# A change to a kernel

A Trainium2 kernel in raw Bass. Each change is traced through the code before it is run; then its result is given, and at the end why.

## The inputs

From the reference program:

~~~python
kernel_name = 'mk_metaformer_d1_conv_nchw128_r2_7d71d3'
_drawn_inputs = setup_inputs
def setup_inputs(seed: int=0):
    np.random.seed(seed)
    _w = jnp.asarray
    def _rec_inputs():
        import jax
        import jax.numpy as jnp
        _gk = jax.random.key(seed)
        x = 7.22e-05 + 1 * jax.random.normal(jax.random.fold_in(_gk, 1), (16, 64, 32, 32), jnp.float32)
        return x
    x = _rec_inputs()
    def _L0_conv_setup():
        import jax, jax.numpy as jnp
        import numpy as np
        from jax import lax
        def _conv2d_nchw(x, w, pad_h):
            return lax.conv_general_dilated(x, w, window_strides=(1, 1), padding=((pad_h, pad_h), (0, 0)), dimension_numbers=('NCHW', 'OIHW', 'NCHW'))
        key = jax.random.key(seed)
        ks = jax.random.split(key, 7)
        B, C, S, W = (16, 64, 32, 32)
        NH = 64
        return {'image': jax.random.normal(ks[0], (B, C, S, W), dtype=jnp.float32), 'w_itos': jax.random.normal(ks[1], (4 * NH, C, 3, 1), dtype=jnp.float32) * 0.05, 'b_itos': jax.random.normal(ks[2], (4 * NH,), dtype=jnp.float32) * 0.05, 'w_stos': jax.random.normal(ks[3], (4 * NH, NH, 3, 1), dtype=jnp.float32) * 0.05, 'b_stos': jax.random.normal(ks[4], (4 * NH,), dtype=jnp.float32) * 0.05, 'h0': jax.random.normal(ks[5], (NH, W, 1), dtype=jnp.float32), 'c0': jax.random.normal(ks[6], (NH, W, 1), dtype=jnp.float32)}
    _L0_conv_all = _L0_conv_setup()
    _L0_conv_in = {k: v for k, v in _L0_conv_all.items() if k in ('w_itos', 'b_itos', 'w_stos', 'b_stos', 'h0', 'c0')}
    del _L0_conv_all
    def _L0_ffn_setup():
        import jax, jax.numpy as jnp
        import numpy as np
        B, S, D, E, H, O, K = (256, 1024, 64, 32, 256, 64, 8)
        key = jax.random.key(seed)
        k0, k1, k2, k3 = jax.random.split(key, 4)
        x = jax.random.normal(k0, (B, S, D), dtype=jnp.float32)
        gate_w = jax.random.normal(k1, (E, D), dtype=jnp.float32) * (1.0 / np.sqrt(D))
        gate_b = jnp.zeros((E,), dtype=jnp.float32)
        weight1 = jax.random.uniform(k2, (E, D + 1, H), dtype=jnp.float32, minval=-1.0, maxval=1.0) * (1.0 / np.sqrt(D + 1))
        weight2 = jax.random.uniform(k3, (E, H + 1, O), dtype=jnp.float32, minval=-1.0, maxval=1.0) * (1.0 / np.sqrt(H + 1))
        return {'x': x, 'gate_w': gate_w, 'gate_b': gate_b, 'weight1': weight1, 'weight2': weight2}
    _L0_ffn_all = _L0_ffn_setup()
    _L0_ffn_in = {k: v for k, v in _L0_ffn_all.items() if k in ('gate_w', 'gate_b', 'weight1', 'weight2')}
    del _L0_ffn_all
    return {'x': x, 'L0_conv_w_itos': _L0_conv_in['w_itos'], 'L0_conv_b_itos': _L0_conv_in['b_itos'], 'L0_conv_w_stos': _L0_conv_in['w_stos'], 'L0_conv_b_stos': _L0_conv_in['b_stos'], 'L0_conv_h0': _L0_conv_in['h0'], 'L0_conv_c0': _L0_conv_in['c0'], 'L0_ffn_gate_w': _L0_ffn_in['gate_w'], 'L0_ffn_gate_b': _L0_ffn_in['gate_b'], 'L0_ffn_weight1': _L0_ffn_in['weight1'], 'L0_ffn_weight2': _L0_ffn_in['weight2']}
def setup_inputs(seed=0):
    import zlib
    import numpy as np
    out = dict(_drawn_inputs(seed))
    spreads = {'L0_ffn_gate_b': (0.0, 0.1)}
    factors = {'L0_conv_b_stos': 3.137,
     'L0_ffn_gate_w': 8.0,
     'L0_ffn_weight1': 8.0,
     'L0_ffn_weight2': 8.0}
    for name, (base, spread) in spreads.items():
        noise = np.random.default_rng([zlib.crc32(name.encode()), seed]).standard_normal(out[name].shape)
        drawn = base * np.exp(spread * noise) if base else spread * noise
        out[name] = jnp.asarray(drawn.astype(out[name].dtype))
    for name, factor in factors.items():
        out[name] = (out[name] * factor).astype(out[name].dtype)
    return out
~~~

## The kernel

This version passes the check below. Parts that the changes do not touch are left out, as marked.

~~~python
from contextlib import ExitStack
import concourse.bass as bass
from concourse import mybir
F32 = mybir.dt.float32
F16 = mybir.dt.float16
ACT = mybir.ActivationFunctionType
ALU = mybir.AluOpType
AX = mybir.AxisListType
B, C, S, W = 16, 64, 32, 32
E, K, H = 32, 8, 256
NB = B // 2
COLS = NB * W
RT = 4
TOK = RT * W
NT = S // RT
NG = NB // 2
QUAD = 4
GATES = 4 * C
GATE_ORDER = (3, 2, 0, 1)
PAD = W + 2
W_STACKS = ((0, 0, 0), (0, 1, 1), (1, 0, 0), (1, 1, 1), (1, 2, 2), (0, 0, 1), (1, 0, 1))
X_PARTS, H_PARTS, X_PAIR, H_PAIR = (0, 1), (2, 3, 4), 5, 6
EPS_CONV, EPS_FFN = 1e-6, 1e-5
DMA = 16
BN = 6
X_LOADS = ((0, 1), (1, 2), (2, 4), (4, 8))
AHEAD = 3
class Tile:
    def __init__(self, n, half, par):
        self.n, self.half, self.par = n, half, par
    def shift(self, d):
        p = self.par + d
        return Tile(self.n + d, self.half + p // 2, p % 2)
def known(v):
    return isinstance(v, int)
def wait(eng, sem, value):
    if not known(value) or value > 0:
        eng.wait_ge(sem, value)
def metaformer(nc, x, w_itos, b_itos, w_stos, b_stos, h0, c0, gate_w, gate_b, w1, w2, out, scratch0, scratch1):
    ctx = ExitStack()
    with ctx:
        def sb(name, shape, dt=F32):
            return ctx.enter_context(nc.sbuf_tensor(name, shape, dt))
        def sem(name):
            return ctx.enter_context(nc.semaphore(name))
        ident = sb("ident", [128, 128])
# ... lines 47 to 59 left out
        w2s = sb("w2s", [128, 2, E, C])
        b2_rows = sb("b2_rows", [E, C])
        b2 = sb("b2", [C, E])
# ... lines 63 to 80 left out
        h32 = sb("h32", [128, 2, COLS])
        cell = sb("cell", [128, 2, COLS])
        fc = sb("fc", [128, COLS])
        ig = sb("ig", [128, COLS])
        x1t = sb("x1t", [128, 2, NB, TOK])
        xtok = sb("xtok", [128, NT, B, C])
        st1 = sb("st1", [128, B, BN])
        v1 = sb("v1", [128, 4, B])
        r1 = sb("r1", [128, B])
        r1t = sb("r1t", [B, TOK])
        rfs = sb("rfs", [128, NT, B])
        rbf = sb("rbf", [128, NG, TOK])
        lgr = sb("lgr", [128, NG, TOK])
        lg = sb("lg", [128, NG, NT, TOK])
        top = sb("top", [128, NG, K])
        top_e = sb("top_e", [128, NG, K])
# ... lines 97 to 99 left out
        rsum = sb("rsum", [128, NG])
        pooled = sg_o[:, :].rearrange("p (g c) -> p g c", c=C)
        pmean = sb("pmean", [128, NG])
        mask = sb("mask", [128, 2])
        rmask = sb("rmask", [128, NG, 2])
        tail_room = x_stks[:, :, :, :, :].rearrange("p a b c k -> p (a b c k)").bitcast(F32)
        unpicked = [tail_room[:, NT * TOK * p:NT * TOK * p + NT * TOK] for p in range(2)]
        y = tail_room[:, 2 * NT * TOK:].rearrange("p (a k) -> p a k", a=2)
        hid = xtok[:, 0:2, :, :].rearrange("p a b c -> p (a b c)").rearrange("p (q h) -> p q h", h=H)
        hid_t = rb_xr[:, :, :].rearrange("p a (q k j) -> p (a q) k j", k=2, j=128)
        pool_t = w_stack[0:C + 1, :, :, :].rearrange("p a n k -> p (a n k)")[:, 0:2 * B * E] \
            .rearrange("p (e i) -> p e i", e=E)
        o_t = h32[0:C, :, :].rearrange("p a (i e) -> p (a i) e", e=E)
        o_blk = cell[:, :, :].rearrange("p a (g h c) -> p (a g) h c", h=2, c=C)
        pick_t = x1t[:, :, :, :]
        psum = [ctx.enter_context(nc.psum_tensor(f"ps{i}", [128, 512], F32)) for i in range(8)]
        ps_of, ps_ig = psum[0:2], psum[2:4]
        ps_t = psum[4:6]
        ps_lg, ps_r = psum[6], psum[7]
        PICK_BANKS = psum[4:6] + psum[0:2]
        HID_BANKS = psum[0:2] + psum[4:6]
        HT_BANKS = psum[2:4] + psum[6:8]
        Y_BANKS = psum
        s_const = sem("s_const")
        s_const2 = sem("s_const2")
        s_wld = sem("s_wld")
        s_wld2 = sem("s_wld2")
        s_mask = sem("s_mask")
# ... lines 128 to 131 left out
        s_lgr = sem("s_lgr")
        s_rsum = sem("s_rsum")
# ... lines 134 to 169 left out
        s_x1f = sem("s_x1f")
        s_ft = sem("s_ft")
        s_xtok = sem("s_xtok")
        s_bn1 = sem("s_bn1")
        s_fin1 = sem("s_fin1")
        s_r1 = sem("s_r1")
        s_rfs = sem("s_rfs")
        s_r1t = sem("s_r1t")
        s_r1c = sem("s_r1c")
        s_scr1 = sem("s_scr1")
        s_rbf = sem("s_rbf")
        s_lg = sem("s_lg")
        s_lgm = sem("s_lgm")
        s_top = sem("s_top")
        s_sub = sem("s_sub")
        s_exp = sem("s_exp")
        s_tope = sem("s_tope")
        s_unp = sem("s_unp")
        s_pick = sem("s_pick")
        s_pt = sem("s_pt")
        s_ptm = sem("s_ptm")
        s_pool = sem("s_pool")
# ... lines 192 to 197 left out
        s_hte = sem("s_hte")
        s_o = sem("s_o")
        s_oe = sem("s_oe")
        s_ot = sem("s_ot")
        s_ob = sem("s_ob")
        s_y = sem("s_y")
        s_ye = sem("s_ye")
        s_out = [sem(f"s_out{p}") for p in range(2)]
        x_cm = x.rearrange("(a b) c s w -> a c b (s w)", a=2)
        out_cm = out.rearrange("(a b) c s w -> a c b (s w)", a=2)
        NSTK = 6
        def half(h):
            return slice(C * h, C * h + C)
        def hi_rows(h):
            return slice(C * h, C * h + C)
        def lo_rows(h):
            return slice(C * (1 - h), C * (1 - h) + C)
        block = ctx.enter_context(nc.Block())
        @block.sync
        def _(q):
            def load_x_in(t):
                q.wait_ge(s_p0t, 2 * t.n)
                for h in range(2):
                    q.dma_start(x_in[half(h), :, :], x_cm[h, :, :, bass.ds(t.n * TOK, TOK)]).then_inc(s_xin, DMA)
            def store_r0(t):
                q.wait_ge(s_r0c, t.n)
                q.dma_start(scratch0[t.par], r0t[:, t.par, :]).then_inc(s_scr0, DMA)
            def spread_r0(t):
                q.wait_ge(s_scr0, DMA * t.n)
                for h in range(2):
                    q.dma_start(rb[half(h), :, :], scratch0[t.par].rearrange("(b h) t -> h b t", h=2)[h]
                                .partition_broadcast(C)).then_inc(s_rb, DMA)
            def stack_x(t):
                for h in range(2):
                    q.wait_ge(s_xhi, 2 * t.n + h + 1)
                    hi = x_parts[t.par][h][hi_rows(h), :, :]
                    pair, below = x_pair[t.par][h], x_pair[1 - t.par][h]
                    q.dma_start(pair[0:C, 1:RT, :], hi[:, 0:RT - 1, :]).then_inc(s_stk, DMA)
                    q.dma_start(pair[C:2 * C, :, :], hi).then_inc(s_stk, DMA)
                    q.dma_start(below[0:C, 0:1, :], hi[:, RT - 1:RT, :]).then_inc(s_stk, DMA)
            def spread_r1(t):
                q.wait_ge(s_r1c, t.n + 1)
                q.dma_start(scratch1[:, :], r1t[:, :]).then_inc(s_scr1, DMA)
                q.wait_ge(s_scr1, DMA * (t.n + 1))
                r_g = scratch1.rearrange("(g q) t -> q g t", q=QUAD)
                for k in range(QUAD):
                    q.dma_start(rbf[E * k:E * k + E, :, :], r_g[k].partition_broadcast(E)).then_inc(s_rbf, DMA)
            def keep_x1(t):
                q.wait_ge(s_x1, RT * (t.n + 1))
                q.dma_start(xc[:, :, bass.ds(t.n, 1), :], x1t[:, t.par, :, :].unsqueeze(2)).then_inc(s_x1f, DMA)
            def phase(t, first=False, left=AHEAD):
                if not first and left >= AHEAD:
                    load_x_in(t.shift(AHEAD))
                if not first:
                    keep_x1(t.shift(-1))
                if left > 0:
                    stack_x(t.shift(1))
                if left > 1:
                    store_r0(t.shift(2))
                    spread_r0(t.shift(2))
                if not first:
                    spread_r1(t.shift(-1))
            t0, t7 = Tile(0, 0, 0), Tile(NT - 1, (NT - 1) // 2, 1)
            def load_x(k):
                a, b = X_LOADS[k]
                for h in range(2):
                    q.dma_start(xc[half(h), :, a:b, :], x_cm[h, :, :, a * TOK:b * TOK]
                                .rearrange("c b (n t) -> c b n t", t=TOK)).then_inc(s_x[k], DMA)
# ... lines 266 to 295 left out
            for left in (2, 1, 0):
                phase(t7.shift(-left), left=left)
            keep_x1(t7)
            spread_r1(t7)
            q.dma_start(w1s[:, :, :], w1.rearrange("e k h -> k e h")).then_inc(s_w12, DMA)
            for k in range(2):
                q.dma_start(w2s[:, k, :, :], w2[:, 128 * k:128 * k + 128, :].rearrange("e k o -> k e o")) \
                    .then_inc(s_w12, DMA)
            for b in range(NB):
                q.wait_ge(s_ye, 2 * b + 2)
                for h in range(2):
                    q.dma_start(out_cm[h, :, b, :], y[half(h), b % 2, :]).then_inc(s_out[b % 2], DMA)
            for p in range(2):
                q.wait_ge(s_out[p], DMA * NB)
        @block.gpsimd
        def _(p):
            p.memset(gw_rows[:, :], 0.0).then_inc(s_zero, 1)
            p.memset(ident[:, :], 0.0).then_inc(s_const, 1)
            p.wait_ge(s_const, 1)
            p.affine_select(out=ident[:, :], in_=ident[:, :], compare_op=ALU.not_equal, fill=1.0,
# ... lines 316 to 325 left out
            def rsqrt0(t):
                p.wait_ge(s_fin0, 5 * (t.n + 1))
                if known(t.n) and t.n == 2:
                    p.wait_ge(s_xs, 2)
                elif not known(t.n) or t.n > 2:
                    p.wait_ge(s_r0t, t.n - 2)
                p.tensor_tensor(r0[:, t.par, :], v0[:, t.par, 1, :], pow_exp[:, :], ALU.pow).then_inc(s_r0, 1)
            def rsqrt1(t):
                p.wait_ge(s_fin1, 5 * (t.n + 1))
                p.tensor_tensor(r1[:, :], v1[:, 1, :], pow_exp[:, :], ALU.pow).then_inc(s_r1, 1)
            def residual(t, i):
                n = RT * t.n + i
                p.wait_ge(s_h32, n + 1)
                rows = slice(W * i, W * i + W)
                p.tensor_tensor(x1t[:, t.par, :, rows].unsqueeze(2), xc[:, :, bass.ds(t.n, 1), rows],
                                h32[:, i % 2, :].rearrange("p (b w) -> p b w", w=W).unsqueeze(2), ALU.add) \
                    .then_inc(s_x1, 1)
            def scale_logits(t):
                p.wait_ge(s_lgr, t.n + 1)
                p.wait_ge(s_rbf, QUAD * DMA * (t.n + 1))
                p.tensor_tensor(lg[:, :, bass.ds(t.n, 1), :], lgr[:, :, :].unsqueeze(2), rbf[:, :, :].unsqueeze(2),
                                ALU.mult).then_inc(s_lgm, 1)
# ... lines 348 to 355 left out
            def lo_of_x(t):
                p.wait_ge(s_xhi, 2 * t.n + 1)
                p.tensor_tensor(x_parts[t.par][0][lo_rows(0), :, :],
                                xr[half(0), :, :, :].rearrange("p s b w -> p s (b w)"),
                                x_parts[t.par][0][hi_rows(0), :, :], ALU.subtract).then_inc(s_xlo[0], 1)
            def phase(t, first=False, left=AHEAD):
                residual(t, 0)
                if left > 0:
                    scale_rows(t.shift(1), t.n)
                residual(t, 1)
                if not first:
                    rsqrt1(t.shift(-1))
                if left > 0:
                    if first:
                        p.wait_ge(s_x1, 2)
                    else:
                        p.wait_ge(s_r1, t.n)
                    lo_of_x(t.shift(1))
                    p.wait_ge(s_xlo[0], t.n + 2)
                residual(t, 2)
                residual(t, 3)
                if left >= AHEAD:
                    rsqrt0(t.shift(AHEAD))
                if not first:
                    p.wait_ge(s_x1f, DMA * t.n)
                    scale_logits(t.shift(-1))
            t0, t7 = Tile(0, 0, 0), Tile(NT - 1, (NT - 1) // 2, 1)
# ... lines 383 to 396 left out
            for left in (2, 1, 0):
                phase(t7.shift(-left), left=left)
            rsqrt1(t7)
            scale_logits(t7)
        @block.scalar
        def _(a):
            def hi_of_x0():
                for h in range(2):
                    for k in range(2):
                        a.wait_ge(s_xst, k + 1)
                        ins = a.activation(x_parts[0][h][hi_rows(h), :, 4 * W * k:4 * W * k + 4 * W]
                                           .rearrange("p s (b w) -> p s b w", w=W),
                                           ps_t[k][half(h), :].rearrange("p (b s w) -> p s b w", s=RT, w=W), ACT.Copy)
                    ins.then_inc(s_xhi, 1)
            def hi_of_x(t):
                a.wait_ge(s_conv, RT * t.n - 3)
                for h in range(2):
                    a.wait_ge(s_xr, t.n)
                    a.activation(x_parts[t.par][h][hi_rows(h), :, :],
                                 xr[half(h), :, :, :].rearrange("p s b w -> p s (b w)"), ACT.Copy).then_inc(s_xhi, 1)
            def hi_part(n, slot, par):
                for h in range(2):
                    a.activation(h_stk[par][h][hi_rows(h), :, 1:W + 1],
                                 h32[half(h), slot, :].rearrange("p (b w) -> p b w", w=W), ACT.Copy) \
                        .then_inc(s_hhi, 1)
# ... lines 422 to 437 left out
            def keep_tokens(t):
                for k in range(2):
                    a.wait_ge(s_ft, 2 * t.n + k + 1)
                    a.activation(xtok[:, bass.ds(t.n, 1), 8 * k:8 * k + 8, :].rearrange("p t b c -> p t (b c)"),
                                 ps_t[k][:, :].unsqueeze(1), ACT.Copy).then_inc(s_xtok, 1)
            def keep_logits(t):
                a.wait_ge(s_lg, t.n + 1)
                a.activation(lgr[:, :, :].rearrange("p g t -> p (g t)"), ps_lg[:, :], ACT.Copy).then_inc(s_lgr, 1)
            def phase(t, first=False, left=AHEAD):
                step(t, 0, between=None if first else t.shift(-1))
                step(t, 1)
                if left > 0:
                    hi_of_x(t.shift(1))
                step(t, 2)
                if not first:
                    keep_logits(t.shift(-1))
                step(t, 3)
# ... lines 455 to 471 left out
            keep_tokens(t7)
            a.wait_ge(s_lgm, NT - 1)
            keep_logits(t7)
            for g in range(NG):
                a.wait_ge(s_sub, 2 * g + 2)
                tokens = lg[:, g, :, :].rearrange("p t k -> p (t k)")
                a.activation(tokens, tokens, ACT.Exp, bias=gb_sub[:, g:g + 1], accum_out=esum[:, g:g + 1]) \
                    .then_inc(s_exp, 1)
                a.activation(top_e[:, g, :], top[:, g, :], ACT.Exp, bias=gb_sub[:, g:g + 1]).then_inc(s_exp, 1)
            a.wait_ge(s_po, 1)
            a.wait_ge(s_const2, 2)
            a.activation(pool_t[0:C, :, 0:B], psum[3][0:C, :].rearrange("p (i e) -> p e i", e=E), ACT.Copy) \
                .then_inc(s_pot, 1)
            for k in range(4):
                a.wait_ge(s_hid, k + 1)
                a.activation(hid[:, 2 * k:2 * k + 2, :].rearrange("p q h -> p (q h)"), HID_BANKS[k][:, :], ACT.Gelu) \
                    .then_inc(s_gelu, 1)
        @block.vector
        def _(v):
            def variances(t, st, var, s_bn, count, s_fin, eps):
                v.wait_ge(s_bn, count)
                v.tensor_tensor(var[:, 0, :], st[:, :, 1], st[:, :, 4], ALU.subtract).then_inc(s_fin, 1)
                v.tensor_scalar(var[:, 1, :], st[:, :, 2], 1.0 / C, eps, ALU.mult, ALU.add).then_inc(s_fin, 1)
                v.wait_ge(s_fin, 5 * t.n + 2)
                v.scalar_tensor_tensor(var[:, 2, :], var[:, 0, :], 0.25, var[:, 0, :], ALU.mult, ALU.mult) \
                    .then_inc(s_fin, 1)
                v.scalar_tensor_tensor(var[:, 3, :], st[:, :, 5], 1.0 / C, var[:, 1, :], ALU.mult, ALU.add) \
                    .then_inc(s_fin, 1)
                v.wait_ge(s_fin, 5 * t.n + 4)
                v.tensor_tensor(var[:, 1, :], var[:, 2, :], var[:, 3, :], ALU.add).then_inc(s_fin, 1)
            def stats0(t, banks):
                for k in range(2):
                    if k == 0 and (not known(t.n) or t.n > 1):
                        v.wait_ge(s_r0, t.n - 1)
                    v.wait_ge(s_p0t, 2 * t.n + k + 1)
                    for b in range(8):
                        ins = v.bn_stats(st0[:, t.par, 8 * k + b, :], banks[k][:, C * b:C * b + C])
                    ins.then_inc(s_bn0, 1)
            def variances0(t):
                variances(t, st0[:, t.par, :, :], v0[:, t.par, :, :], s_bn0, 2 * t.n + 2, s_fin0, EPS_CONV)
            def scale_tokens0():
                v.wait_ge(s_r0, 1)
                for k in range(2):
                    v.tensor_tensor(xtok[:, 0, 8 * k:8 * k + 8, :], ps_t[k][:, :].rearrange("p (b c) -> p b c", c=C),
                                    r0[:, 0, 8 * k:8 * k + 8].unsqueeze(2).to_broadcast([128, 8, C]), ALU.mult) \
                        .then_inc(s_xs, 1)
            def keep_r0t(t):
                v.wait_ge(s_r0t, t.n)
                if not known(t.n) or t.n > 2:
                    v.wait_ge(s_scr0, DMA * (t.n - 2))
                v.tensor_copy(r0t[:, t.par, :], ps_r[0:B, 0:TOK]).then_inc(s_r0c, 1)
# ... lines 523 to 532 left out
            def lo_of_x(t):
                v.wait_ge(s_xhi, 2 * t.n + 2)
                v.tensor_tensor(x_parts[t.par][1][lo_rows(1), :, :],
                                xr[half(1), :, :, :].rearrange("p s b w -> p s (b w)"),
                                x_parts[t.par][1][hi_rows(1), :, :], ALU.subtract).then_inc(s_xlo[1], 1)
# ... lines 538 to 561 left out
            def stats1(t):
                v.wait_ge(s_xtok, 2 * t.n + 2)
                for b in range(B):
                    ins = v.bn_stats(st1[:, b, :], xtok[:, bass.ds(t.n, 1), b, :].rearrange("p t c -> p (t c)"))
                ins.then_inc(s_bn1, 1)
                variances(t, st1, v1, s_bn1, t.n + 1, s_fin1, EPS_FFN)
            def keep_r1(t):
                v.wait_ge(s_r1, t.n + 1)
                v.tensor_copy(rfs[:, bass.ds(t.n, 1), :], r1[:, :].unsqueeze(1)).then_inc(s_rfs, 1)
                v.wait_ge(s_r1t, t.n + 1)
                v.tensor_copy(r1t[:, :], ps_r[0:B, 0:TOK]).then_inc(s_r1c, 1)
            def phase(t, first=False, left=AHEAD):
                ahead = t.shift(AHEAD)
                for i in range(RT):
                    step(t, i)
                    if i == 1 and left > 1:
                        keep_r0t(t.shift(2))
                    if i == 0 and not first:
                        stats1(t.shift(-1))
                    if i == 1 and left >= AHEAD:
                        stats0(ahead, ps_t)
                    if i == 2 and not first:
                        keep_r1(t.shift(-1))
                    if i == 2 and left > 0:
                        lo_of_x(t.shift(1))
                    if i == 3 and left >= AHEAD:
                        variances0(ahead)
            t0, t7 = Tile(0, 0, 0), Tile(NT - 1, (NT - 1) // 2, 1)
            for k in range(QUAD):
                for h in range(2):
                    v.memset(mask[E * k:E * k + E, h:h + 1], float(k % 2 == h)).then_inc(s_mask, 1)
            for t, banks in ((t0, ps_t), (t0.shift(1), psum[6:8])):
                stats0(t, banks)
                variances0(t)
            scale_tokens0()
            v.wait_ge(s_wld, 4 * DMA)
            for m in range(2):
                v.tensor_reduce(w_mean[:, m, :], w_rows[:, m, 0, :].rearrange("p (c k) -> p k c", k=3)[:, 0:2, :],
                                AX.X, ALU.add).then_inc(s_wstep, 1)
            v.wait_ge(s_wstep, 2)
            v.tensor_scalar(w_mean[:, :, :], w_mean[:, :, :], 1.0 / C, None, ALU.mult).then_inc(s_wstep, 1)
# ... lines 603 to 641 left out
            for left in (2, 1, 0):
                phase(t7.shift(-left), left=left)
            stats1(t7)
            keep_r1(t7)
            def tokens(g):
                return lg[:, g, :, :].rearrange("p t k -> p (t k)")
            def best(g):
                v.max(top[:, g, :], tokens(g)).then_inc(s_top, 1)
                v.wait_ge(s_top, g + 1)
                v.tensor_tensor(gb_max[:, g:g + 1], top[:, g, 0:1], gbias[:, :], ALU.add).then_inc(s_sub, 1)
                v.wait_ge(s_sub, 2 * g + 1)
                v.tensor_tensor(gb_sub[:, g:g + 1], gbias[:, :], gb_max[:, g:g + 1], ALU.subtract).then_inc(s_sub, 1)
            def pick(g):
                v.wait_ge(s_exp, 2 * g + 2)
                wait(v, s_pick, g - 1)
                v.match_replace(unpicked[g % 2], top_e[:, g, :], tokens(g), 0.0).then_inc(s_unp, 1)
                v.reciprocal(rsum[:, g:g + 1], esum[:, g:g + 1]).then_inc(s_rsum, 1)
                v.wait_ge(s_unp, g + 1)
                v.tensor_tensor(tokens(g), tokens(g), unpicked[g % 2], ALU.subtract).then_inc(s_pick, 1)
            def keep_picks(g):
                wait(v, s_pool, g - 1)
                for k in range(2):
                    v.wait_ge(s_pt, 2 * g + k + 1)
                    scale = rfs[:, 4 * k:4 * k + 4, QUAD * g:QUAD * g + QUAD].unsqueeze(3) \
                        .to_broadcast([128, 4, QUAD, E])
                    v.tensor_tensor(pick_t[:, g % 2, 4 * k:4 * k + 4, :].rearrange("p t (q e) -> p t q e", e=E),
                                    PICK_BANKS[2 * (g % 2) + k][:, :].rearrange("p (t q e) -> p t q e", q=QUAD, e=E),
                                    scale, ALU.mult).then_inc(s_ptm, 1)
            v.wait_ge(s_lgm, NT)
            v.wait_ge(s_x1f, DMA * NT)
            best(0)
            best(1)
            pick(0)
            best(2)
            pick(1)
            keep_picks(0)
            best(3)
            pick(2)
            keep_picks(1)
            pick(3)
            keep_picks(2)
            keep_picks(3)
            v.wait_ge(s_pool, NG)
            v.wait_ge(s_rsum, NG)
            v.tensor_tensor(pooled[:, :, :], psum[2][:, 0:NG * C].rearrange("p (g c) -> p g c", c=C),
                            rsum[:, :].unsqueeze(2).to_broadcast([128, NG, C]), ALU.mult).then_inc(s_pe, 1)
            v.wait_ge(s_mask, 2 * QUAD)
            v.tensor_tensor(rmask[:, :, :], rsum[:, :].unsqueeze(2).to_broadcast([128, NG, 2]),
                            mask[:, :].unsqueeze(1).to_broadcast([128, NG, 2]), ALU.mult).then_inc(s_rsum, 1)
            v.wait_ge(s_pe, 1)
            v.tensor_reduce(pmean[:, :], pooled[:, :, :], AX.X, ALU.add).then_inc(s_pe, 1)
            v.wait_ge(s_pe, 2)
            v.scalar_tensor_tensor(pooled[:, :, :], pmean[:, :].unsqueeze(2).to_broadcast([128, NG, C]), -1.0 / C,
                                   pooled[:, :, :], ALU.mult, ALU.add).then_inc(s_pe, 1)
            for k in range(4):
                v.wait_ge(s_ht, k + 1)
                v.tensor_copy(hid_t[:, 2 * k:2 * k + 2, :, :].rearrange("p q k j -> p (q k j)"), HT_BANKS[k][:, :]) \
                    .then_inc(s_hte, 1)
            v.wait_ge(s_o, 1)
            v.tensor_tensor(o_t[:, :, :], psum[0][0:C, :].rearrange("p (e i) -> p i e", i=B),
                            b2[:, :].unsqueeze(1).to_broadcast([C, B, E]), ALU.add).then_inc(s_oe, 1)
            v.wait_ge(s_ot, 1)
            v.wait_ge(s_rsum, NG + 1)
            v.tensor_tensor(o_blk[:, :, :, :],
                            psum[1][:, 0:NG * C].rearrange("p (g c) -> p g c", c=C).unsqueeze(2)
                            .to_broadcast([128, NG, 2, C]),
                            rmask[:, :, :].unsqueeze(3).to_broadcast([128, NG, 2, C]), ALU.mult).then_inc(s_ob, 1)
            for n in range(2 * NB):
                b, k = n // 2, n % 2
                v.wait_ge(s_y, n + 1)
                if b >= 2 and k == 0:
                    v.wait_ge(s_out[b % 2], 2 * DMA * (b // 2))
                v.tensor_tensor(y[:, b % 2, 512 * k:512 * k + 512], Y_BANKS[n % 8][:, :],
                                xc[:, b, 4 * k:4 * k + 4, :].rearrange("p t k -> p (t k)"), ALU.add).then_inc(s_ye, 1)
        @block.tensor
        def _(pe):
            def turn(out_, in_, rows):
                return pe.transpose(out_, in_, ident[0:rows, 0:rows])
            def conv_rows(t, i):
# ... lines 721 to 758 left out
            def turn_in(banks, image):
                for k in range(2):
                    for b in range(4):
                        ins = turn(banks[k][:, 128 * b:128 * b + 128], image(4 * k + b), 128)
                    ins.then_inc(s_p0t, 1)
            def turn_r0(t):
                pe.wait_ge(s_r0, t.n + 1)
                turn(ps_r[0:B, 0:TOK], r0[:, t.par, :], 128).then_inc(s_r0t, 1)
            def turn_x1(t):
                pe.wait_ge(s_x1, RT * (t.n + 1))
                for k in range(2):
                    for b in range(4):
                        ins = turn(ps_t[k][:, 128 * b:128 * b + 128], x1t[:, t.par, 4 * k + b, :], 128)
                    ins.then_inc(s_ft, 1)
            def logits(t):
                for g in range(NG):
                    for j in range(2):
                        ins = pe.matmul(ps_lg[C * j:C * j + C, TOK * g:TOK * g + TOK], gw[:, :],
                                        x1t[:, t.par, 2 * g + j, :], start=g == 0, stop=g == NG - 1)
                ins.then_inc(s_lg, 1)
            def turn_r1(t):
                pe.wait_ge(s_r1, t.n + 1)
                turn(ps_r[0:B, 0:TOK], r1[:, :], 128).then_inc(s_r1t, 1)
            def phase(t, first=False, left=AHEAD):
                for i in range(RT):
                    conv_state(t, i, between=None if first or i else t.shift(-1))
                    if i == 1 and left >= AHEAD:
                        if first:
                            pe.wait_ge(s_bn0, 2 * AHEAD)
                            turn_in(ps_t, lambda b: xc[:, b, AHEAD, :])
                        else:
                            pe.wait_ge(s_xtok, 2 * t.n)
                            pe.wait_ge(s_xin, 2 * DMA * t.n)
                            turn_in(ps_t, lambda b: x_in[:, b, :])
                    if i == 1 and not first:
                        logits(t.shift(-1))
                    if i < RT - 1:
                        conv_rows(t, i + 1)
                    elif left > 0:
                        conv_rows(t.shift(1), 0)
                    if i == 0 and left > 1:
                        turn_r0(t.shift(2))
                    if i == 2 and not first:
                        if left > 1:
                            pe.wait_ge(s_r0c, t.n + 2)
                        turn_r1(t.shift(-1))
# ... lines 805 to 839 left out
                phase(t7.shift(-left), left=left)
            turn_x1(t7)
            logits(t7)
            turn_r1(t7)
            def turn_picks(g):
                pe.wait_ge(s_pick, g + 1)
                wait(pe, s_ptm, 2 * (g - 1))
                for k in range(2):
                    for m in range(4):
                        ins = turn(PICK_BANKS[2 * (g % 2) + k][:, 128 * m:128 * m + 128], lg[:, g, 4 * k + m, :], 128)
                    ins.then_inc(s_pt, 1)
            def pool(g):
                pe.wait_ge(s_ptm, 2 * g + 2)
                for m in range(NT):
                    for k in range(QUAD):
                        ins = pe.matmul(psum[2][E * k:E * k + E, C * g:C * g + C], pick_t[:, g % 2, m, E * k:E * k + E],
                                        xtok[:, m, QUAD * g + k, :], start=g + m == 0,
                                        stop=g == NG - 1 and m == NT - 1)
                ins.then_inc(s_pool, 1)
            turn_picks(0)
            for g in range(NG):
# ... lines 861 to 879 left out
                    ins = turn(HT_BANKS[k][:, 128 * m:128 * m + 128],
                               hid[:, 2 * k + m // 2, 128 * (m % 2):128 * (m % 2) + 128], 128)
                ins.then_inc(s_ht, 1)
            for e in range(E):
                if e % 8 == 0:
                    pe.wait_ge(s_hte, e // 8 + 1)
                for k in range(2):
                    ins = pe.matmul(psum[0][0:C, B * e:B * e + B], w2s[:, k, e, :],
                                    hid_t[:, e // QUAD, k, E * (e % QUAD):E * (e % QUAD) + B],
                                    start=e + k == 0, stop=e == E - 1 and k == 1)
            ins.then_inc(s_o, 1)
            pe.wait_ge(s_oe, 1)
            for g in range(NG):
                ins = turn(psum[1][:, C * g:C * g + C],
                           o_t[:, QUAD * g:QUAD * g + QUAD, :].rearrange("p i e -> p (i e)"), C)
            ins.then_inc(s_ot, 1)
            pe.wait_ge(s_ob, 1)
            for n in range(2 * NB):
                b, k = n // 2, n % 2
                g, j = b // 2, b % 2
                if n >= 8 and k == 0:
                    pe.wait_ge(s_ye, n - 6)
                pe.matmul(Y_BANKS[n % 8][:, :], o_blk[C * j:C * j + C, g, :, :].rearrange("p h c -> p (h c)"),
                          lg[C * j:C * j + C, g, 4 * k:4 * k + 4, :].rearrange("p t k -> p (t k)"),
                          start=True, stop=True).then_inc(s_y, 1)
_INS = ["x", "L0_conv_w_itos", "L0_conv_b_itos", "L0_conv_w_stos", "L0_conv_b_stos", "L0_conv_h0", "L0_conv_c0",
        "L0_ffn_gate_w", "L0_ffn_gate_b", "L0_ffn_weight1", "L0_ffn_weight2"]
def kernel(**inputs):
# ... lines 908 to 912 left out
    for name in _INS:
        a = np.ascontiguousarray(inputs[name])
        arrays[f"in_{name}"] = a
        args.append(nc.dram_tensor(f"in_{name}", a.shape, F32, kind="ExternalInput").ap())
    args.append(nc.dram_tensor("out", (B, C, S, W), F32, kind="ExternalOutput").ap())
    args.append(nc.dram_tensor("scratch0", (2, B, TOK), F32, kind="Internal").ap())
    args.append(nc.dram_tensor("scratch1", (B, TOK), F32, kind="Internal").ap())
# ... lines 920 to 923 left out
~~~

## The check

Each version is built for the chip and then run in the instruction-level simulator with its race detector on. The run must end, and the outputs must be finite and agree with the reference within bounds. A version can fail by a data race, a semaphore race, a deadlock, NaN or inf, wrong values, a read of memory that it has not written, or a refusal by the build. The simulator fills memory that was never written with NaN and refuses most reads of bytes that still belong to an earlier tile. The race detector takes semaphore waits and drains, with what follows from them, as order. Queue order serves between TensorE's matmuls and transposes, except in the row-tile case below; on another engine it does not order a compute instruction's write after an earlier compute instruction's read, whatever the distance. It also counts as data races, when nothing orders them, two engines on one PSUM bank and 32-partition quadrant, reads included; two matmuls from different row tiles of one tiling mode into one bank and quadrant; and two Pool instructions in which different Q7 cores both read or both write the same 16 partitions, the cores being counted from each operand's start partition. A wait on an engine's compute instruction covers its earlier compute instructions. Most reads of SBUF or PSUM bytes last written under another tensor's name are refused, padding included.

## Change 1, to the kernel above

~~~diff
--- before.py
+++ after.py
@@ -21,6 +21,7 @@
 W_STACKS = ((0, 0, 0), (0, 1, 1), (1, 0, 0), (1, 1, 1), (1, 2, 2), (0, 0, 1), (1, 0, 1))
 X_PARTS, H_PARTS, X_PAIR, H_PAIR = (0, 1), (2, 3, 4), 5, 6
 EPS_CONV, EPS_FFN = 1e-6, 1e-5
+YS = 4
 DMA = 16
 BN = 6
 X_LOADS = ((0, 1), (1, 2), (2, 4), (4, 8))
@@ -88,7 +89,6 @@
         v1 = sb("v1", [128, 4, B])
         r1 = sb("r1", [128, B])
         r1t = sb("r1t", [B, TOK])
-        rfs = sb("rfs", [128, NT, B])
         rbf = sb("rbf", [128, NG, TOK])
         lgr = sb("lgr", [128, NG, TOK])
         lg = sb("lg", [128, NG, NT, TOK])
@@ -100,17 +100,18 @@
         rsum = sb("rsum", [128, NG])
         pooled = sg_o[:, :].rearrange("p (g c) -> p g c", c=C)
         pmean = sb("pmean", [128, NG])
-        mask = sb("mask", [128, 2])
-        rmask = sb("rmask", [128, NG, 2])
+        mask = sb("mask", [128, QUAD])
+        rmask = sb("rmask", [128, NG, QUAD])
         tail_room = x_stks[:, :, :, :, :].rearrange("p a b c k -> p (a b c k)").bitcast(F32)
-        unpicked = [tail_room[:, NT * TOK * p:NT * TOK * p + NT * TOK] for p in range(2)]
-        y = tail_room[:, 2 * NT * TOK:].rearrange("p (a k) -> p a k", a=2)
+        unpicked = [tail_room[:, NT * TOK * g:NT * TOK * g + NT * TOK] for g in range(NG)]
+        y = tail_room.rearrange("p (a k) -> p a k", a=YS)
         hid = xtok[:, 0:2, :, :].rearrange("p a b c -> p (a b c)").rearrange("p (q h) -> p q h", h=H)
         hid_t = rb_xr[:, :, :].rearrange("p a (q k j) -> p (a q) k j", k=2, j=128)
         pool_t = w_stack[0:C + 1, :, :, :].rearrange("p a n k -> p (a n k)")[:, 0:2 * B * E] \
             .rearrange("p (e i) -> p e i", e=E)
-        o_t = h32[0:C, :, :].rearrange("p a (i e) -> p (a i) e", e=E)
-        o_blk = cell[:, :, :].rearrange("p a (g h c) -> p (a g) h c", h=2, c=C)
+        o_img = h32[:, :, :].rearrange("p a k -> p (a k)")
+        o_t = lgr[0:C, :, :].rearrange("p g (i e) -> p (g i) e", e=E)
+        o_blk = x1t[:, 0, :, :].rearrange("p b k -> p (b k)").rearrange("p (g q c) -> p g q c", g=NG, q=QUAD)
         pick_t = x1t[:, :, :, :]
         psum = [ctx.enter_context(nc.psum_tensor(f"ps{i}", [128, 512], F32)) for i in range(8)]
         ps_of, ps_ig = psum[0:2], psum[2:4]
@@ -119,7 +120,9 @@
         PICK_BANKS = psum[4:6] + psum[0:2]
         HID_BANKS = psum[0:2] + psum[4:6]
         HT_BANKS = psum[2:4] + psum[6:8]
-        Y_BANKS = psum
+        OT_BANKS = (psum[1], psum[4])
+        OB_BANK = psum[5]
+        Y_BANKS = psum[6:8] + psum[2:4] + psum[0:2] + psum[4:6]
         s_const = sem("s_const")
         s_const2 = sem("s_const2")
         s_wld = sem("s_wld")
@@ -173,19 +176,21 @@
         s_bn1 = sem("s_bn1")
         s_fin1 = sem("s_fin1")
         s_r1 = sem("s_r1")
-        s_rfs = sem("s_rfs")
+        s_xts = sem("s_xts")
+        s_rb1 = sem("s_rb1")
         s_r1t = sem("s_r1t")
         s_r1c = sem("s_r1c")
         s_scr1 = sem("s_scr1")
         s_rbf = sem("s_rbf")
         s_lg = sem("s_lg")
         s_lgm = sem("s_lgm")
+        s_lgm7 = sem("s_lgm7")
         s_top = sem("s_top")
         s_sub = sem("s_sub")
         s_exp = sem("s_exp")
         s_tope = sem("s_tope")
         s_unp = sem("s_unp")
-        s_pick = sem("s_pick")
+        s_pick = [sem(f"s_pick{g}") for g in range(NG)]
         s_pt = sem("s_pt")
         s_ptm = sem("s_ptm")
         s_pool = sem("s_pool")
@@ -202,7 +207,9 @@
         s_ob = sem("s_ob")
         s_y = sem("s_y")
         s_ye = sem("s_ye")
-        s_out = [sem(f"s_out{p}") for p in range(2)]
+        s_oi = sem("s_oi")
+        s_oie = sem("s_oie")
+        s_out = [sem(f"s_out{p}") for p in range(YS)]
         x_cm = x.rearrange("(a b) c s w -> a c b (s w)", a=2)
         out_cm = out.rearrange("(a b) c s w -> a c b (s w)", a=2)
         NSTK = 6
@@ -296,7 +303,6 @@
             for left in (2, 1, 0):
                 phase(t7.shift(-left), left=left)
             keep_x1(t7)
-            spread_r1(t7)
             q.dma_start(w1s[:, :, :], w1.rearrange("e k h -> k e h")).then_inc(s_w12, DMA)
             for k in range(2):
                 q.dma_start(w2s[:, k, :, :], w2[:, 128 * k:128 * k + 128, :].rearrange("e k o -> k e o")) \
@@ -304,9 +310,9 @@
             for b in range(NB):
                 q.wait_ge(s_ye, 2 * b + 2)
                 for h in range(2):
-                    q.dma_start(out_cm[h, :, b, :], y[half(h), b % 2, :]).then_inc(s_out[b % 2], DMA)
-            for p in range(2):
-                q.wait_ge(s_out[p], DMA * NB)
+                    q.dma_start(out_cm[h, :, b, :], y[half(h), b % YS, :]).then_inc(s_out[b % YS], DMA)
+            for p in range(YS):
+                q.wait_ge(s_out[p], 2 * DMA * NB // YS)
         @block.gpsimd
         def _(p):
             p.memset(gw_rows[:, :], 0.0).then_inc(s_zero, 1)
@@ -333,6 +339,11 @@
             def rsqrt1(t):
                 p.wait_ge(s_fin1, 5 * (t.n + 1))
                 p.tensor_tensor(r1[:, :], v1[:, 1, :], pow_exp[:, :], ALU.pow).then_inc(s_r1, 1)
+            def scale_tokens(t):
+                p.wait_ge(s_r1, t.n + 1)
+                here = xtok[:, bass.ds(t.n, 1), :, :].rearrange("p t b c -> p (t b) c")
+                p.tensor_tensor(here, here, r1[:, :].unsqueeze(2).to_broadcast([128, B, C]), ALU.mult) \
+                    .then_inc(s_xts, 1)
             def residual(t, i):
                 n = RT * t.n + i
                 p.wait_ge(s_h32, n + 1)
@@ -373,6 +384,8 @@
                     lo_of_x(t.shift(1))
                     p.wait_ge(s_xlo[0], t.n + 2)
                 residual(t, 2)
+                if not first:
+                    scale_tokens(t.shift(-1))
                 residual(t, 3)
                 if left >= AHEAD:
                     rsqrt0(t.shift(AHEAD))
@@ -397,7 +410,11 @@
             for left in (2, 1, 0):
                 phase(t7.shift(-left), left=left)
             rsqrt1(t7)
-            scale_logits(t7)
+            scale_tokens(t7)
+            for g in range(NG - 1):
+                p.wait_ge(s_unp, g + 1)
+                tokens = lg[:, g, :, :].rearrange("p t k -> p (t k)")
+                p.tensor_tensor(tokens, tokens, unpicked[g], ALU.subtract).then_inc(s_pick[g], 1)
         @block.scalar
         def _(a):
             def hi_of_x0():
@@ -472,12 +489,28 @@
             keep_tokens(t7)
             a.wait_ge(s_lgm, NT - 1)
             keep_logits(t7)
-            for g in range(NG):
+            def exponentials(g):
                 a.wait_ge(s_sub, 2 * g + 2)
                 tokens = lg[:, g, :, :].rearrange("p t k -> p (t k)")
                 a.activation(tokens, tokens, ACT.Exp, bias=gb_sub[:, g:g + 1], accum_out=esum[:, g:g + 1]) \
                     .then_inc(s_exp, 1)
                 a.activation(top_e[:, g, :], top[:, g, :], ACT.Exp, bias=gb_sub[:, g:g + 1]).then_inc(s_exp, 1)
+            def keep_picks(g):
+                if g == 0:
+                    a.wait_ge(s_x1f, DMA * NT)
+                if g > 1:
+                    a.wait_ge(s_pool, g - 1)
+                for k in range(2):
+                    a.wait_ge(s_pt, 2 * g + k + 1)
+                    a.activation(pick_t[:, g % 2, 4 * k:4 * k + 4, :].rearrange("p t e -> p (t e)"),
+                                 PICK_BANKS[2 * (g % 2) + k][:, :], ACT.Copy).then_inc(s_ptm, 1)
+            exponentials(0)
+            exponentials(1)
+            exponentials(2)
+            keep_picks(0)
+            exponentials(3)
+            for g in range(1, NG):
+                keep_picks(g)
             a.wait_ge(s_po, 1)
             a.wait_ge(s_const2, 2)
             a.activation(pool_t[0:C, :, 0:B], psum[3][0:C, :].rearrange("p (i e) -> p e i", e=E), ACT.Copy) \
@@ -486,6 +519,8 @@
                 a.wait_ge(s_hid, k + 1)
                 a.activation(hid[:, 2 * k:2 * k + 2, :].rearrange("p q h -> p (q h)"), HID_BANKS[k][:, :], ACT.Gelu) \
                     .then_inc(s_gelu, 1)
+            a.wait_ge(s_oi, 1)
+            a.activation(o_img[:, :], psum[0][:, :], ACT.Copy).then_inc(s_oie, 1)
         @block.vector
         def _(v):
             def variances(t, st, var, s_bn, count, s_fin, eps):
@@ -567,7 +602,6 @@
                 variances(t, st1, v1, s_bn1, t.n + 1, s_fin1, EPS_FFN)
             def keep_r1(t):
                 v.wait_ge(s_r1, t.n + 1)
-                v.tensor_copy(rfs[:, bass.ds(t.n, 1), :], r1[:, :].unsqueeze(1)).then_inc(s_rfs, 1)
                 v.wait_ge(s_r1t, t.n + 1)
                 v.tensor_copy(r1t[:, :], ps_r[0:B, 0:TOK]).then_inc(s_r1c, 1)
             def phase(t, first=False, left=AHEAD):
@@ -588,8 +622,8 @@
                         variances0(ahead)
             t0, t7 = Tile(0, 0, 0), Tile(NT - 1, (NT - 1) // 2, 1)
             for k in range(QUAD):
-                for h in range(2):
-                    v.memset(mask[E * k:E * k + E, h:h + 1], float(k % 2 == h)).then_inc(s_mask, 1)
+                for q in range(QUAD):
+                    v.memset(mask[E * k:E * k + E, q:q + 1], float(k == q)).then_inc(s_mask, 1)
             for t, banks in ((t0, ps_t), (t0.shift(1), psum[6:8])):
                 stats0(t, banks)
                 variances0(t)
@@ -642,7 +676,6 @@
             for left in (2, 1, 0):
                 phase(t7.shift(-left), left=left)
             stats1(t7)
-            keep_r1(t7)
             def tokens(g):
                 return lg[:, g, :, :].rearrange("p t k -> p (t k)")
             def best(g):
@@ -653,41 +686,31 @@
                 v.tensor_tensor(gb_sub[:, g:g + 1], gbias[:, :], gb_max[:, g:g + 1], ALU.subtract).then_inc(s_sub, 1)
             def pick(g):
                 v.wait_ge(s_exp, 2 * g + 2)
-                wait(v, s_pick, g - 1)
-                v.match_replace(unpicked[g % 2], top_e[:, g, :], tokens(g), 0.0).then_inc(s_unp, 1)
+                v.match_replace(unpicked[g], top_e[:, g, :], tokens(g), 0.0).then_inc(s_unp, 1)
                 v.reciprocal(rsum[:, g:g + 1], esum[:, g:g + 1]).then_inc(s_rsum, 1)
-                v.wait_ge(s_unp, g + 1)
-                v.tensor_tensor(tokens(g), tokens(g), unpicked[g % 2], ALU.subtract).then_inc(s_pick, 1)
-            def keep_picks(g):
-                wait(v, s_pool, g - 1)
-                for k in range(2):
-                    v.wait_ge(s_pt, 2 * g + k + 1)
-                    scale = rfs[:, 4 * k:4 * k + 4, QUAD * g:QUAD * g + QUAD].unsqueeze(3) \
-                        .to_broadcast([128, 4, QUAD, E])
-                    v.tensor_tensor(pick_t[:, g % 2, 4 * k:4 * k + 4, :].rearrange("p t (q e) -> p t q e", e=E),
-                                    PICK_BANKS[2 * (g % 2) + k][:, :].rearrange("p (t q e) -> p t q e", q=QUAD, e=E),
-                                    scale, ALU.mult).then_inc(s_ptm, 1)
-            v.wait_ge(s_lgm, NT)
-            v.wait_ge(s_x1f, DMA * NT)
+            v.wait_ge(s_lgr, NT)
+            v.wait_ge(s_rb1, 1)
+            v.tensor_tensor(lg[:, :, NT - 1, :], lgr[:, :, :], psum[0][:, :].rearrange("p (g t) -> p g t", t=TOK),
+                            ALU.mult).then_inc(s_lgm7, 1)
+            v.wait_ge(s_lgm7, 1)
+            v.wait_ge(s_lgm, NT - 1)
             best(0)
             best(1)
             pick(0)
             best(2)
             pick(1)
-            keep_picks(0)
             best(3)
             pick(2)
-            keep_picks(1)
             pick(3)
-            keep_picks(2)
-            keep_picks(3)
+            v.wait_ge(s_unp, NG)
+            v.tensor_tensor(tokens(NG - 1), tokens(NG - 1), unpicked[NG - 1], ALU.subtract).then_inc(s_pick[NG - 1], 1)
             v.wait_ge(s_pool, NG)
             v.wait_ge(s_rsum, NG)
             v.tensor_tensor(pooled[:, :, :], psum[2][:, 0:NG * C].rearrange("p (g c) -> p g c", c=C),
                             rsum[:, :].unsqueeze(2).to_broadcast([128, NG, C]), ALU.mult).then_inc(s_pe, 1)
-            v.wait_ge(s_mask, 2 * QUAD)
-            v.tensor_tensor(rmask[:, :, :], rsum[:, :].unsqueeze(2).to_broadcast([128, NG, 2]),
-                            mask[:, :].unsqueeze(1).to_broadcast([128, NG, 2]), ALU.mult).then_inc(s_rsum, 1)
+            v.wait_ge(s_mask, QUAD * QUAD)
+            v.tensor_tensor(rmask[:, :, :], rsum[:, :].unsqueeze(2).to_broadcast([128, NG, QUAD]),
+                            mask[:, :].unsqueeze(1).to_broadcast([128, NG, QUAD]), ALU.mult).then_inc(s_rsum, 1)
             v.wait_ge(s_pe, 1)
             v.tensor_reduce(pmean[:, :], pooled[:, :, :], AX.X, ALU.add).then_inc(s_pe, 1)
             v.wait_ge(s_pe, 2)
@@ -697,21 +720,23 @@
                 v.wait_ge(s_ht, k + 1)
                 v.tensor_copy(hid_t[:, 2 * k:2 * k + 2, :, :].rearrange("p q k j -> p (q k j)"), HT_BANKS[k][:, :]) \
                     .then_inc(s_hte, 1)
-            v.wait_ge(s_o, 1)
-            v.tensor_tensor(o_t[:, :, :], psum[0][0:C, :].rearrange("p (e i) -> p i e", i=B),
-                            b2[:, :].unsqueeze(1).to_broadcast([C, B, E]), ALU.add).then_inc(s_oe, 1)
+            for m in range(2):
+                v.wait_ge(s_o, m + 1)
+                v.tensor_tensor(o_t[:, :, B * m:B * m + B].rearrange("p i (q j) -> p i q j", j=QUAD),
+                                OT_BANKS[m][0:C, :].rearrange("p (q j i) -> p i q j", q=4, j=QUAD)[:, 0:B, :, :],
+                                b2[:, B * m:B * m + B].rearrange("p (q j) -> p q j", j=QUAD).unsqueeze(1)
+                                .to_broadcast([C, B, 4, QUAD]), ALU.add).then_inc(s_oe, 1)
             v.wait_ge(s_ot, 1)
             v.wait_ge(s_rsum, NG + 1)
-            v.tensor_tensor(o_blk[:, :, :, :],
-                            psum[1][:, 0:NG * C].rearrange("p (g c) -> p g c", c=C).unsqueeze(2)
-                            .to_broadcast([128, NG, 2, C]),
-                            rmask[:, :, :].unsqueeze(3).to_broadcast([128, NG, 2, C]), ALU.mult).then_inc(s_ob, 1)
+            for g in range(NG):
+                v.tensor_tensor(o_blk[:, g, :, :], OB_BANK[:, C * g:C * g + C].unsqueeze(1).to_broadcast([128, QUAD, C]),
+                                rmask[:, g, :].unsqueeze(2).to_broadcast([128, QUAD, C]), ALU.mult).then_inc(s_ob, 1)
             for n in range(2 * NB):
                 b, k = n // 2, n % 2
                 v.wait_ge(s_y, n + 1)
-                if b >= 2 and k == 0:
-                    v.wait_ge(s_out[b % 2], 2 * DMA * (b // 2))
-                v.tensor_tensor(y[:, b % 2, 512 * k:512 * k + 512], Y_BANKS[n % 8][:, :],
+                if b >= YS and k == 0:
+                    v.wait_ge(s_out[b % YS], 2 * DMA * (b // YS))
+                v.tensor_tensor(y[:, b % YS, 512 * k:512 * k + 512], Y_BANKS[n % 8][:, :],
                                 xc[:, b, 4 * k:4 * k + 4, :].rearrange("p t k -> p (t k)"), ALU.add).then_inc(s_ye, 1)
         @block.tensor
         def _(pe):
@@ -840,9 +865,15 @@
                 phase(t7.shift(-left), left=left)
             turn_x1(t7)
             logits(t7)
-            turn_r1(t7)
+            pe.wait_ge(s_r1, NT)
+            for g in range(NG):
+                for q in range(QUAD):
+                    ins = pe.matmul(psum[0][E * q:E * q + E, TOK * g:TOK * g + TOK],
+                                    r1[:, QUAD * g + q:QUAD * g + q + 1].to_broadcast([128, E]), ident[:, :],
+                                    start=g == 0, stop=g == NG - 1)
+            ins.then_inc(s_rb1, 1)
             def turn_picks(g):
-                pe.wait_ge(s_pick, g + 1)
+                pe.wait_ge(s_pick[g], 1)
                 wait(pe, s_ptm, 2 * (g - 1))
                 for k in range(2):
                     for m in range(4):
@@ -850,6 +881,7 @@
                     ins.then_inc(s_pt, 1)
             def pool(g):
                 pe.wait_ge(s_ptm, 2 * g + 2)
+                pe.wait_ge(s_xts, NT)
                 for m in range(NT):
                     for k in range(QUAD):
                         ins = pe.matmul(psum[2][E * k:E * k + E, C * g:C * g + C], pick_t[:, g % 2, m, E * k:E * k + E],
@@ -880,27 +912,34 @@
                     ins = turn(HT_BANKS[k][:, 128 * m:128 * m + 128],
                                hid[:, 2 * k + m // 2, 128 * (m % 2):128 * (m % 2) + 128], 128)
                 ins.then_inc(s_ht, 1)
-            for e in range(E):
-                if e % 8 == 0:
-                    pe.wait_ge(s_hte, e // 8 + 1)
+            for q in range(E // QUAD):
+                if q % 2 == 0:
+                    pe.wait_ge(s_hte, q // 2 + 1)
                 for k in range(2):
-                    ins = pe.matmul(psum[0][0:C, B * e:B * e + B], w2s[:, k, e, :],
-                                    hid_t[:, e // QUAD, k, E * (e % QUAD):E * (e % QUAD) + B],
-                                    start=e + k == 0, stop=e == E - 1 and k == 1)
-            ins.then_inc(s_o, 1)
-            pe.wait_ge(s_oe, 1)
+                    for j in range(QUAD):
+                        ins = pe.matmul(psum[0][E * j:E * j + E, C * q:C * q + C], hid_t[:, q, k, E * j:E * j + E],
+                                        w2s[:, k, QUAD * q + j, :], start=q + k == 0,
+                                        stop=q == E // QUAD - 1 and k == 1)
+            ins.then_inc(s_oi, 1)
+            pe.wait_ge(s_oie, 1)
+            for m in range(2):
+                for q in range(4):
+                    ins = turn(OT_BANKS[m][0:C, 128 * q:128 * q + 128], o_img[:, C * (4 * m + q):][:, 0:C], 128)
+                ins.then_inc(s_o, 1)
+            pe.wait_ge(s_oe, 2)
             for g in range(NG):
-                ins = turn(psum[1][:, C * g:C * g + C],
+                ins = turn(OB_BANK[:, C * g:C * g + C],
                            o_t[:, QUAD * g:QUAD * g + QUAD, :].rearrange("p i e -> p (i e)"), C)
             ins.then_inc(s_ot, 1)
-            pe.wait_ge(s_ob, 1)
             for n in range(2 * NB):
                 b, k = n // 2, n % 2
                 g, j = b // 2, b % 2
+                if n % 4 == 0:
+                    pe.wait_ge(s_ob, 1 if n == 0 else NG)
                 if n >= 8 and k == 0:
                     pe.wait_ge(s_ye, n - 6)
-                pe.matmul(Y_BANKS[n % 8][:, :], o_blk[C * j:C * j + C, g, :, :].rearrange("p h c -> p (h c)"),
-                          lg[C * j:C * j + C, g, 4 * k:4 * k + 4, :].rearrange("p t k -> p (t k)"),
+                pe.matmul(Y_BANKS[n % 8][:, :], o_blk[:, g, 2 * j:2 * j + 2, :].rearrange("p h c -> p (h c)"),
+                          lg[:, g, 4 * k:4 * k + 4, :].rearrange("p t k -> p (t k)"),
                           start=True, stop=True).then_inc(s_y, 1)
 _INS = ["x", "L0_conv_w_itos", "L0_conv_b_itos", "L0_conv_w_stos", "L0_conv_b_stos", "L0_conv_h0", "L0_conv_c0",
         "L0_ffn_gate_w", "L0_ffn_gate_b", "L0_ffn_weight1", "L0_ffn_weight2"]
~~~

### Trace

**Step 1. Hunks in order.**
- `YS = 4`; `rfs` removed.
- `mask` becomes [128, 4] and `rmask` [128, 4, 4].
- `unpicked` has four slots and `y` four, both over `tail_room`.
- `o_img` lies on `h32`, `o_t` on `lgr`, `o_blk` on `x1t[:, 0]`.
- `OT_BANKS` are psum 1 and 4, `OB_BANK` is psum 5, `Y_BANKS` is reordered.
- New semaphores are `s_xts`, `s_rb1`, `s_lgm7`, `s_oi`, `s_oie`, four `s_pick` and four `s_out`.
- Sync drops `spread_r1(t7)`; outputs use `b % YS`.
- Pool gains `scale_tokens` and three subtractions, and loses `scale_logits(t7)`.
- Scalar gains `keep_picks` and the `o_img` copy.
- Vector loses `keep_r1(t7)`, gains the tile 7 logit product, and its `o_t` and `o_blk` writes change.
- TensorE gains the r1 broadcast matmuls in psum 0, a regrouped second expert layer, image turns and K=128 output matmuls.

**Step 2. Pool, `r1` and `xtok`.** Does `rsqrt1(t)` overwrite `r1` while `scale_tokens(t-1)` still reads it? Queue order does not serve here. In phase t, `scale_tokens(t-1)` precedes `residual(t, 3)`, which raises `s_x1` to 4(t+1). `turn_x1(t)` waits for that, then come `s_ft`, `s_xtok` and `stats1(t)`, and `rsqrt1(t)` waits `s_fin1` at 5(t+1). A wait on `residual(t, 3)` covers the earlier Pool read, so the overwrite is ordered. TensorE's read in `turn_r1(t-1)` is covered by `keep_r1(t-1)`, which precedes `stats1(t)` on the Vector queue with its `s_r1t` wait. The in-place write of `xtok[t]` follows the `bn_stats` reads through `s_fin1` and `s_r1`. Calls are t = 0..6 in phases 1..7, then t7: eight, which meets `pe.wait_ge(s_xts, NT)`. The (t b) grouping has strides 1024 and 64, which compose. The row scale moves from the picks to the tokens, the same product under the sum.

**Step 3. Tile 7 logits.** `scale_logits` now runs for t = 0..6, so `s_lgm` ends at 7. Scalar waits 7 before `keep_logits(t7)` and Vector waits 7 before `best(0)`, so neither hangs. The broadcast matmul has lhsT = `r1[:, 4g+q]` repeated 32 times and rhs = ident, so row 32q+e, column 128g+t is r1[t, 4g+q]. Internal image order is 2b+h; logits place b=2g+j, half h at 64j+32h, which is q=2j+h. These match. `start=g == 0` clears one quadrant's bits per q, and later g overwrite their own clear columns. Psum 0 had gate readers; `s_r1` = 8 stands behind all steps through `s_h32`, `s_x1` and `stats1(t7)`. Vector waits `s_rb1`, reads one PSUM input, and waits `s_lgm7` before `v.max`. No fault appears here.

**Step 4. What went with removed blocks.** Vector's `s_x1f` wait of 128 moved to Scalar's `keep_picks(0)`, the first write into `x1t`. Vector's final reads of `xc` receive it through `s_ptm`, pool, and `v.wait_ge(s_pool, NG)`. Without `spread_r1(t7)`, the `w1s`/`w2s` loads are issued earlier. `w2s` is its own tensor; the definition of `w1s` is left out and is not guessed. No printed line waits on `s_rfs`.

**Step 5. `tail_room`.** The old layout was 2048 floats plus two 1024-float outputs: 4096. Four unpicked slots and four y slots fit exactly. Does `unpicked[2]` meet conv operands still in use? Vector waited `s_rb1`, raised by TensorE after its last conv matmul. The stacking DMAs' waits are in left-out lines. Pool reads slots 0..2 before `s_pick[0..2]`, TensorE waits those before any `s_y`, so y writes come later. Slot 3 is closed by `s_pick[3]` the same way.

**Step 6. Pick pipeline and deadlock.** Vector runs best 0, best 1, pick 0, best 2, pick 1, best 3, pick 2, pick 3. Scalar runs exp 0, 1, 2, keep 0, exp 3, keep 1..3. Exp 2 needs best 2, which needs only exp 0. Keep 0 needs turn 0, hence Pool's subtraction after pick 0. Exp 3 follows; pick 3 then frees turn 3. No cycle is visible, though part of the TensorE loop is left out. Turn 1 writes psum 0 and 1 after `s_pick[1]`, behind Vector's psum 0 read. Keep 2 waits `s_pool` ≥ 1, keep 3 waits 2: the slot's previous reader is done. Pool's in-place write follows `match_replace` through `s_unp`; Vector's own waits `s_unp` = 4.

**Step 7. Second expert layer.** For q = 0, k = 0, j = 0..3 each start clears quadrant j; q = 0, k = 1 adds; q = 1 overwrites columns 64..127; the last is q = 7, k = 1. Every matmul has K = 128, so there is one row tile. Columns 16..31 of each expert group in `hid_t` are now used: are they written? `HT_BANKS[k][:, :]` is copied whole, and Gelu reads all 128 rows of each bank, so bytes exist. The padding rows' origin is partly left out, but they feed only output rows i ≥ 16, and finite rows survive the identity turn. The slice `[:, 0:B]` drops them. Psum 0's last reader is Gelu 0, before hid's first turn and hence `s_hte` ≥ 1.

**Step 8. Turns and `o_t`.** Turn m, q yields [64, 128] with column 32j+i. Expert 16m+4q+j = 4(4m+q)+j, which matches both the destination and `b2`. Psum 1, 4 and 5 were read by Gelu, all before `s_oie`. `lgr` is rewritten by Vector after its own read, closed by the `s_lgm7` wait. `lgr` as [64, 16, 32] is contiguous. `h32` is rewritten by Scalar long after the last residual, through the pick chain.

**Step 9. `o_blk` and outputs.** 4·4·64 = 1024 floats fit `x1t[:, 0]`; its readers ended at `s_pool` = 4. The 16 mask memsets match `QUAD * QUAD`. lhsT is [128, 128] with columns h, c, and the mask keeps quadrant 2j+h: the right image. `s_ob`: n = 0..3 needs g = 0, value 1; n = 4 waits 4. Banks: n = 0..3 use psum 6, 7, 2, 3, released by `s_hte` = 4; n = 4..6 use 0, 1, 4, released by `s_oie` and `s_oe` = 2; n = 7 uses psum 5, whose Vector reads end at `s_ob` = 4. n = 8 waits `s_ye` 2, n = 14 waits 8. `y` slot 0 at b = 4 waits 32 = two DMAs; the end waits 64 each. Full DMA counts are what the Trainium skill's DMA page on the increment by 16 asks for.

**Step 10. Legality and space.** Pool touches only SBUF. Vector operands have at most three free dimensions and one PSUM tensor. On the zero-step stationary operand `r1[...]to_broadcast([128, E])` the Trainium skill does not say; its step fits the operand encoding. `rfs` frees 512 bytes per partition, more than the masks add.

**Step 11. Weighing.** No fault was found. The riskiest new access is `scale_tokens` reading `r1` ahead of the next `rsqrt1`, closed by `p.wait_ge(s_fin1, 5 * (t.n + 1))` with `residual(t, 3)` in its chain. The residual doubt is padding rows, stacking waits and `w1s` in left-out lines. The forecast is a pass.

Verdict before the run: it passes the check (chance of passing: 82 in 100).

### Result

The version passed the check.

## Why change 1 passed

A near version deadlocked:

~~~text
DeadlockException: Deadlock detected!
simulate(): machine quiescent with 50 timeline(s) still parked — deadlock:
  core 0 I-1074: parked on SemWait { wait: SyncWait { sync_type: semaphore, id: 167, ant_name: Some("s_sub"), wait_mode: sem_ge_imm, wait_value: Some(2), wait_reg: None }, receive_overhead_ns: 8 }
  core 0 I-2339: parked on SemWait { wait: SyncWait { sync_type: semaphore, id: 159, ant_name: Some("s_r1t"), wait_mode: sem_ge_imm, wait_value: Some(8), wait_reg: None }, receive_overhead_ns: 7 }
[cut]
~~~

From that version to this one:

~~~diff
--- before.py
+++ after.py
@@ -677,5 +677,4 @@
                 phase(t7.shift(-left), left=left)
             stats1(t7)
-            keep_r1(t7)
             def tokens(g):
                 return lg[:, g, :, :].rearrange("p t k -> p (t k)")
~~~

The easiest break was an unmatched wait for tile 7's `r1`. The change removes `turn_r1(t7)` from TensorE, where broadcast matmuls into `psum[0]` replace it. `turn_r1(t.shift(-1))` runs only in the seven non-first phases, for tiles 0 to 6, so `s_r1t` stops at 7. `keep_r1(t7)` holds `v.wait_ge(s_r1t, t.n + 1)`, which is 8. This version is right because it deletes that call too, along with `spread_r1(t7)`, whose wait was for `s_r1c` at 8. Vector instead goes from `stats1(t7)` to `v.wait_ge(s_lgr, NT)` and `v.wait_ge(s_rb1, 1)`.

The near version differs only by the kept `keep_r1(t7)`. Its message shows I-2339 parked on `s_r1t` with value 8, which is that wait. I-1074 is parked on `s_sub` with value 2: likely `exponentials(0)` on Scalar, starved because Vector never reaches `best(0)`. The original kernel was protected by `turn_r1(t7)`, which supplied the eighth increment. The rule comes from the code's count, and the message confirms it.

The trace in hindsight. The forecast was right. The near version's fault was not closed, though: step 1 lists the loss of `keep_r1(t7)` and of `spread_r1(t7)` but not of `turn_r1(t7)`, and step 4, on removed blocks, never counts `s_r1t` (7 increments) or `s_r1c`. Steps 3 and 6 come nearest, with `s_lgm` at 7 and no visible cycle. Steps 5, 6 and 7 rested partly on left-out lines: the stacking waits, part of the pick loop and the padding rows. Step 4 left `w1s` open in the same way. The pass settles these for the checker, and the build also accepted step 10's zero-step stationary operand; its behaviour on a chip was not run.

To carry over. When a change replaces the last tile's path through a helper, count the increments that remain on each semaphore the helper raised, and check that every wait for the old final value is removed on the other engines and the DMA queue.
